# A change to a kernel

A Trainium2 kernel in raw Bass. Each change is traced through the code before it is run; then its result is given, and at the end why.

## The inputs

From the reference program:

~~~python
kernel_name = 'mk_adaln_ffn_d1_seqx_r4_e41378'
_drawn_inputs = setup_inputs
def setup_inputs(seed: int=0):
    np.random.seed(seed)
    _w = jnp.asarray
    def _rec_inputs():
        import jax
        import jax.numpy as jnp
        _rk = jax.random.key(seed)
        x = -7.109e-05 + 0.9999 * jax.random.normal(jax.random.fold_in(_rk, 1), (128, 64, 1024), jnp.float32)
        _lenS = 64 - jax.random.randint(jax.random.fold_in(_rk, 7), (128,), 0, max(1, 64 // 4) + 1, jnp.int32)
        _lenS2 = 64 - jax.random.randint(jax.random.fold_in(_rk, 8), (128,), 0, max(1, 64 // 4) + 1, jnp.int32)
        itok_B_0_15 = jax.random.randint(jax.random.fold_in(_rk, 11), (128,), 0, 16, jnp.int32)
        return (x, itok_B_0_15)
    x, itok_B_0_15 = _rec_inputs()
    def _L0_cond_setup():
        import jax, jax.numpy as jnp
        import numpy as np
        NUM_CONDITIONS = 16
        IN_CH = 64
        OUT_CH = 64
        B = 64
        T = 1024
        key = jax.random.key(seed)
        k_x, k_w, k_c = jax.random.split(key, 3)
        x = jax.random.normal(k_x, (B, IN_CH, T), dtype=jnp.float32)
        bound = float(np.sqrt(6.0 / IN_CH))
        weights = jax.random.uniform(k_w, (NUM_CONDITIONS, IN_CH, OUT_CH), dtype=jnp.float32, minval=-bound, maxval=bound)
        condition = jax.random.randint(k_c, (B,), 0, NUM_CONDITIONS, dtype=jnp.int64)
        return {'x': x, 'weights': weights, 'condition': condition}
    _L0_cond_all = _L0_cond_setup()
    _L0_cond_in = {k: v for k, v in _L0_cond_all.items() if k in ('weights',)}
    del _L0_cond_all
    def _L0_ffn_setup():
        import jax, jax.numpy as jnp
        import numpy as np
        FP8_MAX = 448.0
        EPS = 1e-12
        key = jax.random.key(seed)
        k1, k2 = jax.random.split(key)
        x = jax.random.normal(k1, (4, 512, 1024), dtype=jnp.float32)
        weight = jax.random.normal(k2, (1024, 1024), dtype=jnp.float32) * 0.02
        bias = jnp.zeros((1024,), dtype=jnp.float32)
        return {'x': x, 'weight': weight, 'bias': bias}
    _L0_ffn_all = _L0_ffn_setup()
    _L0_ffn_in = {k: v for k, v in _L0_ffn_all.items() if k in ('weight', 'bias')}
    del _L0_ffn_all
    return {'x': x, 'itok_B_0_15': itok_B_0_15, 'L0_cond_weights': _L0_cond_in['weights'], 'L0_ffn_weight': _L0_ffn_in['weight'], 'L0_ffn_bias': _L0_ffn_in['bias']}
def setup_inputs(seed=0):
    import zlib
    import numpy as np
    out = dict(_drawn_inputs(seed))
    spreads = {'L0_ffn_bias': (0.0, 0.1)}
    factors = {}
    for name, (base, spread) in spreads.items():
        noise = np.random.default_rng([zlib.crc32(name.encode()), seed]).standard_normal(out[name].shape)
        drawn = base * np.exp(spread * noise) if base else spread * noise
        out[name] = jnp.asarray(drawn.astype(out[name].dtype))
    for name, factor in factors.items():
        out[name] = (out[name] * factor).astype(out[name].dtype)
    return out
~~~

## The kernel

This version passes the check below.

~~~python
import concourse.bass as bass
from concourse import mybir
from contextlib import ExitStack
F32 = mybir.dt.float32
F16 = mybir.dt.float16
I16 = mybir.dt.int16
I32 = mybir.dt.int32
ALU = mybir.AluOpType
ACT = mybir.ActivationFunctionType
AX_X = mybir.AxisListType.X
P = 128
BANK = 512
Q_MAX = 448.0
EPS = 1e-12
RING = 8
SELS = 4
SLOTS = 49
TRANSIT = 5
HOLD = 6
def adaln_ffn_kernel(nc: bass.Bass, x, x_half, cond, cond_w, ffn_wt, ffn_b, out):
    B, C, T = x.shape
    D = C
    NCOND = cond_w.shape[1] // D
    _, O = ffn_wt.shape
    PAIRS = B * C // P
    TC = T // P
    HALVES = O // BANK
    GROUPS = PAIRS // SELS
    assert 2 * C == P and NCOND * D == T and T == 2 * BANK and O == HALVES * BANK and TC == 8 and PAIRS == 64
    x_rows = x.rearrange("b c t -> (b c) t")
    out_rows = out.rearrange("b c t -> (b c) t")
    LAST = PAIRS - RING
    PLACED = LAST - 3
    IN_PSUM = (PLACED, PLACED + 1, PAIRS - 1)
    LATE_SPILLS = (46, 47, 48, 49)
    spilled = [13, 17, 21, 22, 26, 29, 30, 33, 35, 38, 39, 42, *LATE_SPILLS]
    flipped = list(range(PLACED - 3, PLACED)) + list(range(LAST - 1, PAIRS - 2))
    copied = [p for p in range(PAIRS) if p not in IN_PSUM]
    kept = [p for p in copied if p not in spilled and p not in flipped]
    N_SPILL = len(spilled)
    assert len(kept) + len(flipped) + len(LATE_SPILLS) == SLOTS and not set(spilled) & set(flipped)
    def copies(p):
        return sum(k <= p for k in copied)
    LAST_SEL = 52
    FLIP_W = 5
    selected = list(range(LAST)) + [PAIRS - 1] + list(range(LAST, PAIRS - 1))
    W_AT = SLOTS - TC
    W_AT_PAIR = (1, 8, 9, 10, 14, 16, 17, 22)
    W_SCALE_AT = 33
    W_GROUP = 9
    def w_max_at(c):
        return 14 + 2 * c
    def w_clip_at(c):
        return 38 + 2 * c
    def w_free_at(c):
        return 38 + 4 * (c // 2)
    def place_first():
        free = [(0, slot, None) for slot in range(RING, W_AT)]
        free += [(w_free_at(c), W_AT + c, PAIRS + c) for c in range(TC)]
        slot_of, before = {}, {}
        for p in range(PLACED):
            taken = min((f for f in free if f[0] <= p), key=lambda f: f[:2])
            free.remove(taken)
            slot_of[p], before[p] = taken[1:]
            if p in spilled:
                free.append((p + HOLD, taken[1], p))
        return slot_of, before
    slot_of, before = place_first()
    def x_slot(p):
        return SLOTS if p == PAIRS - 1 else p % RING
    def y_slot(p):
        return slot_of[p] if p < PLACED else x_slot(p)
    def x_count(p):
        return p // RING + (p % RING > 0)
    order = [IN_PSUM[0], IN_PSUM[1], kept[0], IN_PSUM[2]] + kept[1:] + spilled
    for k, p in enumerate(flipped):
        order.insert(17 + 5 * k, p)
    flip_steps = [order.index(p) for p in flipped]
    IN_TURN = 3
    FLIP_ROUND = 8
    FLIP_TURN = 6
    FLIP_PLACE = 8
    BACKS = 12
    STORES = 16
    in_turn = [n for n in range(PAIRS) if n not in flip_steps]
    def rounds(n):
        return sum(k not in flip_steps for k in range(n + 1))
    BUFFERS = (0, 2, 3, 1)
    FEW = len(BUFFERS)
    def second_pass_slots():
        free, transfers, x_of, back_of, ready = [(-1.0, "spilled", p, y_slot(p)) for p in LATE_SPILLS], [], {}, {}, []
        for n, p in enumerate(order):
            if n in flip_steps:
                free.append((n + 1.0, "turned", n, y_slot(p)))
            elif p in kept and n != FLIP_PLACE:
                free.append((max(n - 1.6, 0.7), "y", n, y_slot(p)))
            transfers.append((n + 2.6, "store", n))
            ready.append((max(n - 7.0, -1.0), "x", n))
        ready += [(17.0 + 2.3 * j, "back", j) for j in range(N_SPILL)]
        for due, kind, n in sorted(ready):
            taken = min(free)
            free.remove(taken)
            at = max(due, taken[0])
            transfers.append((at, kind, n))
            if kind == "x":
                x_of[n] = taken[1:]
                free.append((max(at, n + 2.6) + 3.0, "result", n, taken[3]))
            else:
                back_of[n] = taken[1:]
                step = order.index(spilled[n])
                free.append((step - 1.6, "y", step, taken[3]))
        return x_of, back_of, [t[1:] for t in sorted(transfers)]
    x_of, back_of, transfers = second_pass_slots()
    def x_slot2(n):
        return x_of[n][2]
    def y_slot2(n):
        return back_of[spilled.index(order[n])][2] if order[n] in spilled else y_slot(order[n])
    LAST_PARTS = [slice(0, BANK), slice(BANK, BANK + BANK // 2), slice(BANK + BANK // 2, O)]
    FIRST_PIECES = [(0, 1), (1, 3), (3, TC)]
    with ExitStack() as ctx:
        def sb(name, shape, dt):
            return ctx.enter_context(nc.sbuf_tensor(name, shape, dt))
        def sem(name):
            return ctx.enter_context(nc.semaphore(name))
        slots = sb("slots", [P, SLOTS + 1, T], F32)
        w_qt = sb("w_qt", [P, TC, O], F16)
        w_sel = sb("w_sel", [P, SELS, P], F32)
        x_q = sb("x_q", [P, 2, T], I16)
        cond_in = sb("cond_in", [1, B], I32)
        w_max = sb("w_max", [P, TC], F32)
        y_max = sb("y_max", [P, PAIRS + 1], F32)
        part_max = sb("part_max", [P, 2], F32)
        all_max = sb("all_max", [P, 2], F32)
        scale = sb("scale", [P, 2], F32)
        scal = sb("scal", [P, 3], F32)
        y_dram = nc.dram_tensor("y_dram", [N_SPILL * P, T], F32)
        bias = slots[:, SLOTS, :]
        w_all = slots[:, SLOTS, :].rearrange("p (k d) -> p k d", k=NCOND)
        consts = x_q[:, :, :].rearrange("p b t -> p (b t)").bitcast(F32)
        ident = consts[:, 0:P]
        ones = consts[:, P:2 * P]
        cond_raw = consts[0:1, 2 * P:2 * P + B].bitcast(I32)
        q_places = [x_q[:, 0, :], x_q[:, 1, :], w_sel[:, :, :].rearrange("p q d -> p (q d)").bitcast(I16)]
        flip_place = slots[:, y_slot(order[FLIP_PLACE]), 0:BANK].bitcast(I16)
        w_pair = consts[:, 3 * P:(3 + FLIP_W) * P].rearrange("p (k d) -> p k d", k=FLIP_W)
        def x_q_of(n):
            return q_places[in_turn.index(n) % IN_TURN]
        def staged(k):
            return slots[:, y_slot2(flip_steps[k]), BANK:].bitcast(F16)
        def turned(k):
            return slots[:, y_slot2(flip_steps[k]), 0:BANK].bitcast(F16)
        def w_raw(c):
            return slots[:, W_AT + c, :]
        def w_int(c):
            return w_qt[:, c, :].bitcast(I16)
        ps = ctx.enter_context(nc.psum_tensor("ps", [P, 4, T], F32))
        last_quarter = ps[:, 0, 0:BANK // 2]
        max_rows = [ps[:, buf, 0:P] for buf in (2, 0)]
        unread = [ps[:, buf, BANK:] for buf in (2, 0)]
        def y_at(p):
            return ps[:, 2 + IN_PSUM.index(p) if p in IN_PSUM[:2] else p % 2, :]
        def product_at(n):
            return ps[:, BUFFERS[n % FEW], :]
        s_cond = sem("cond_ready")
        s_wcond = sem("cond_w_loaded")
        s_wload = [sem(f"w_loaded{c}") for c in range(TC)]
        s_xload = [sem(f"x_loaded{r}") for r in range(RING)]
        s_spill = [sem(f"y_spilled{r}") for r in range(TRANSIT)]
        s_xback = [sem(f"x_loaded_again{r}") for r in range(BACKS)]
        s_yback = [sem(f"y_back{r}") for r in range(4)]
        s_stored = [sem(f"out_stored{r}") for r in range(STORES)]
        s_zero = sem("consts_zeroed")
        s_ones = sem("ones_ready")
        s_const = sem("consts_ready")
        s_sel = sem("w_sel_ready")
        s_selfirst = sem("first_pairs_second_block_ready")
        s_bias = sem("bias_loaded")
        s_chain = sem("dve_chain")
        s_part = sem("max_of_each_partition")
        s_rows = sem("max_in_all_rows")
        s_scal = sem("scales_ready")
        s_wint = sem("w_rounded")
        s_wclip = sem("w_clipped")
        s_round = sem("y_rounded")
        s_biased = sem("x_plus_bias_ready")
        s_xq = sem("x_q_ready")
        s_xhalf = {p: [sem(f"x{p}_loaded{h}") for h in range(2)] for p in (0, PAIRS - 1)}
        s_yfirst = sem("last_y_first_half_done")
        s_rfirst = sem("first_pieces_rounded")
        s_xqfirst = sem("first_pieces_of_x_q_ready")
        s_copyfirst = sem("last_copy_first_half_done")
        s_flround = sem("flipped_y_rounded")
        s_flclip = sem("flipped_y_clipped")
        s_turned = [sem(f"flipped_y_turned{k}") for k in range(len(flipped))]
        s_warm = sem("array_kept_busy")
        s_y = sem("y_done")
        s_yred = sem("y_reduced")
        s_ycopy = sem("y_copied")
        s_main = sem("product_done")
        s_fin = sem("out_ready")
        block = ctx.enter_context(nc.Block())
        @block.sync
        def _(sp):
            def load_x(p):
                if p in s_xhalf:
                    for h in range(2):
                        half_t = slice(h * BANK, (h + 1) * BANK)
                        sp.dma_start(slots[:, x_slot(p), half_t], x_rows[p * P:(p + 1) * P, half_t]
                                     ).then_inc(s_xhalf[p][h], 16)
                    return
                rows = x_half[flipped.index(p)] if p in flipped else x_rows[p * P:(p + 1) * P, :]
                sp.dma_start(slots[:, x_slot(p), :], rows).then_inc(s_xload[x_slot(p)], 16)
            def spill(p):
                sp.wait_ge(s_ycopy, 2 + copies(p))
                j = spilled.index(p)
                sp.dma_start(y_dram[j * P:(j + 1) * P, :], slots[:, y_slot(p), :]).then_inc(s_spill[j % TRANSIT], 16)
            sp.dma_start(slots[0:C, SLOTS, :], cond_w).then_inc(s_wcond, 16)
            for p in range(RING):
                load_x(p)
            for p in range(LAST - 1):
                sp.wait_ge(s_y, RING + p + 1)
                load_x(p + RING)
                if p - 1 in spilled and p - 1 not in LATE_SPILLS:
                    spill(p - 1)
                if p in W_AT_PAIR:
                    c = W_AT_PAIR.index(p)
                    sp.dma_start(w_raw(c), ffn_wt[c * P:(c + 1) * P, :]).then_inc(s_wload[c], 16)
            def wait_for_slot(had):
                kind, m, _ = had
                if kind == "y":
                    sp.wait_ge(s_round, rounds(m))
                elif kind == "spilled":
                    j = spilled.index(m)
                    sp.wait_ge(s_yred, 2 + m + 1)
                    sp.wait_ge(s_spill[j % TRANSIT], 16 * (j // TRANSIT + 1))
                elif kind == "turned":
                    sp.wait_ge(s_main, 2 + m + 1)
                else:
                    sp.wait_ge(s_stored[m % STORES], 16 * (m // STORES + 1))
            def load_again(n):
                wait_for_slot(x_of[n])
                sp.dma_start(slots[:, x_slot2(n), :], x_rows[order[n] * P:(order[n] + 1) * P, :]
                             ).then_inc(s_xback[n % BACKS], 16)
            def store(n):
                sp.wait_ge(s_fin, FEW + n + 1)
                sp.dma_start(out_rows[order[n] * P:(order[n] + 1) * P, :], slots[:, x_slot2(n), :]
                             ).then_inc(s_stored[n % STORES], 16)
            def y_back(j):
                wait_for_slot(back_of[j])
                sp.dma_start(slots[:, back_of[j][2], :], y_dram[j * P:(j + 1) * P, :]).then_inc(s_yback[j % 4], 16)
            sp.wait_ge(s_sel, PAIRS)
            load_x(PAIRS - 1)
            for p in LATE_SPILLS:
                spill(p)
            for kind, n in transfers[:len(LATE_SPILLS)]:
                load_again(n)
            sp.wait_ge(s_y, RING + PAIRS)
            sp.dma_start(bias, ffn_b.rearrange("(a o) -> a o", a=1).broadcast_to([P, O])).then_inc(s_bias, 16)
            for kind, n in transfers[len(LATE_SPILLS):]:
                if kind == "x":
                    load_again(n)
                elif kind == "back":
                    y_back(n)
                elif n < PAIRS - 1:
                    store(n)
            for k, part in enumerate(LAST_PARTS):
                sp.wait_ge(s_fin, FEW + PAIRS + k)
                sp.dma_start(out_rows[order[PAIRS - 1] * P:(order[PAIRS - 1] + 1) * P, part],
                             slots[:, x_slot2(PAIRS - 1), part]).then_inc(s_stored[STORES - 1], 16)
            for r in range(STORES):
                sp.wait_ge(s_stored[r], 16 * (PAIRS // STORES + (r == STORES - 1) * (len(LAST_PARTS) - 1)))
        @block.gpsimd
        def _(pool):
            pool.memset(w_sel[:, :, :], 0.0).then_inc(s_zero, 1)
            pool.memset(ident, 0.0).then_inc(s_zero, 1)
            pool.wait_ge(s_zero, 2)
            pool.affine_select(out=ident, in_=ident, compare_op=ALU.not_equal, fill=1.0, base=0,
                               pattern=[[-1, P]], channel_multiplier=1).then_inc(s_const, 1)
            def place_w(p, h):
                cols = slice(h * D, (h + 1) * D)
                if p in flipped:
                    return slice(0, P), w_pair[:, flipped.index(p) % FLIP_W, cols]
                rows = slice(h * C, (h + 1) * C)
                return rows, w_sel[rows, p % SELS, cols]
            def indices(pairs):
                _, idx = nc.values_load_multi_w_load_instructions(
                    cond_in[0:1, bass.ds(pairs * 4, 4)], engines=[mybir.EngineType.Pool], min_val=0, max_val=NCOND - 1,
                    skip_runtime_bounds_check_because="cond_in is clamped to the table's range")
                return idx
            def take(p, idx, batches=range(2)):
                for h in batches:
                    rows, place = place_w(p, h)
                    last = pool.tensor_copy(place, w_all[rows, bass.ds(idx[2 * (p % 2) + h], 1), :]
                                            .rearrange("p a d -> p (a d)"))
                last.then_inc(s_sel, 1)
            def select(group, first=False, chunks=()):
                for q in range(SELS):
                    if q % 2 == 0:
                        idx = indices(group * (SELS // 2) + q // 2)
                    if first and q < 2:
                        pool.wait_ge(s_wcond, 16 + q)
                    pool.wait_ge(s_y, group * SELS + (RING - SELS + q + 1))
                    p = group * SELS + q
                    if chunks and (p in flipped) != (p - 1 in flipped):
                        pool.wait_ge(s_sel, p)
                    take(p if chunks else q, idx, range(1 if first and q == 0 else 2))
                    if chunks and q % 2 == 1:
                        pool.wait_ge(s_sel, group * SELS + q + 1)
                        if chunks[0] == 0 and q == 1:
                            pool.wait_ge(s_scal, 1)
                        round_w(chunks[q // 2])
                        pool.wait_ge(s_wint, 1 + chunks[q // 2] + 1)
            def round_w(c):
                pool.wait_ge(s_wint, 1 + c)
                pool.tensor_scalar(w_int(c), w_raw(c), scal[:, 0:1], 0.0, ALU.mult, ALU.add).then_inc(s_wint, 1)
            pool.wait_ge(s_const, 1)
            pool.wait_ge(s_cond, 17)
            select(0, first=True)
            with pool.Fori(1, W_GROUP) as group:
                select(group)
            pool.sem_inc(s_wint, 1)
            for k in range(TC // 2):
                select(W_GROUP + k, chunks=(2 * k, 2 * k + 1))
            for p in selected[LAST_SEL:]:
                idx = indices(p // 2)
                done = selected.index(p)
                if (p in flipped) != (selected[done - 1] in flipped):
                    pool.wait_ge(s_sel, done)
                if p in flipped:
                    k = flipped.index(p)
                    if k >= FLIP_W:
                        pool.wait_ge(s_y, RING + flipped[k - FLIP_W] + 1)
                else:
                    user = max(n for n in range(p) if n % SELS == p % SELS and n not in flipped)
                    pool.wait_ge(s_y, RING + user + 1)
                take(p, idx)
        @block.tensor
        def _(pe):
            pe.sem_inc(s_y, RING)
            pe.sem_inc(s_main, 2)
            def spread_max(col):
                pe.wait_ge(s_part, col + 1)
                pe.matmul(max_rows[col], part_max[:, col:col + 1].broadcast_to([P, P]), ident, start=True, stop=True
                          ).then_inc(s_rows, 1)
            def keep_busy(count):
                for _ in range(count):
                    last = pe.matmul(unread[1], w_qt[:, 0, 0:P], w_qt[:, 0, BANK:], start=True, stop=True)
                return last
            def y_of(p):
                pe.wait_ge(s_sel, selected.index(p) + 1)
                if p == 0:
                    pe.wait_ge(s_selfirst, 1)
                if p in copied or p == PAIRS - 1:
                    pe.wait_ge(s_ycopy, copies(p - 1) + 1)
                elif p == IN_PSUM[0]:
                    pe.wait_ge(s_scal, 1)
                if p not in s_xhalf:
                    pe.wait_ge(s_xload[x_slot(p)], 16 * x_count(p))
                if p in flipped:
                    for g in range(2):
                        for h in range(2):
                            rows, cols = slice(g * C, (g + 1) * C), slice(h * D, (h + 1) * D)
                            last = pe.matmul(y_at(p)[cols, g * BANK:(g + 1) * BANK], w_pair[rows, flipped.index(p) % FLIP_W, cols],
                                             slots[rows, x_slot(p), h * BANK:(h + 1) * BANK], start=True, stop=True,
                                             tile_position=(g * C, h * D))
                    last.then_inc(s_y, 1)
                    return
                for c in range(TC):
                    if p in s_xhalf and c % (TC // 2) == 0:
                        pe.wait_ge(s_xhalf[p][c // (TC // 2)], 16)
                    last = pe.matmul(y_at(p)[:, c * P:(c + 1) * P], slots[:, x_slot(p), c * P:(c + 1) * P],
                                     w_sel[:, p % SELS, :], start=True, stop=True)
                    if p == PAIRS - 1 and c == TC // 2 - 1:
                        last.then_inc(s_yfirst, 1)
                last.then_inc(s_y, 1)
            pe.wait_ge(s_ones, 1)
            for _ in range(9):
                pe.matmul(unread[0][:, 0:P], ones, ones, start=True, stop=True)
            pe.wait_ge(s_const, 1)
            for p in range(PAIRS - 1):
                if p == W_SCALE_AT:
                    spread_max(0)
                y_of(p)
            pe.wait_ge(s_wclip, TC)
            y_of(PAIRS - 1)
            pe.wait_ge(s_yred, 2 + PAIRS - 1)
            pe.wait_ge(s_copyfirst, 1)
            keep_busy(3)
            pe.wait_ge(s_ycopy, 2 + len(copied))
            spread_max(1)
            keep_busy(6).then_inc(s_warm, 1)
            def product_half(n, half, c, weights):
                half_out = slice(half * BANK, (half + 1) * BANK)
                return pe.matmul(product_at(n)[:, half_out], weights[:, c * P:(c + 1) * P].bitcast(F16),
                                 w_qt[:, c, half_out], start=(c == 0), stop=(c == TC - 1))
            def product_waits(n):
                pe.wait_ge(s_fin, n + 1)
                if n in flip_steps:
                    pe.wait_ge(s_turned[flip_steps.index(n)], 16)
                else:
                    pe.wait_ge(s_xq, rounds(n))
            def product(n):
                product_waits(n)
                weights = turned(flip_steps.index(n)) if n in flip_steps else x_q_of(n)
                for c in range(TC):
                    for half in range(HALVES):
                        last = product_half(n, half, c, weights)
                last.then_inc(s_main, 1)
            pe.wait_ge(s_warm, 1)
            for c in range(TC):
                for k, (first, end) in enumerate(FIRST_PIECES):
                    if c == first and end < TC:
                        pe.wait_ge(s_xqfirst, k + 1)
                    if c == first and end == TC:
                        pe.wait_ge(s_xq, 1)
                for half in range(HALVES):
                    last = product_half(0, half, c, x_q_of(0))
            last.then_inc(s_main, 1)
            for n in range(1, PAIRS - 1):
                product(n)
            product_waits(PAIRS - 1)
            for c in range(TC):
                last = product_half(PAIRS - 1, 0, c, x_q_of(PAIRS - 1))
            last.then_inc(s_main, 1)
            for part, bank in zip(LAST_PARTS[1:], (product_at(PAIRS - 1)[:, LAST_PARTS[1]], last_quarter)):
                if bank is last_quarter:
                    pe.wait_ge(s_fin, FEW + PAIRS - 3)
                for c in range(TC):
                    last = pe.matmul(bank, x_q_of(PAIRS - 1)[:, c * P:(c + 1) * P].bitcast(F16),
                                     w_qt[:, c, part], start=(c == 0), stop=(c == TC - 1))
                last.then_inc(s_main, 1)
        @block.scalar
        def _(act):
            act.dma_start(cond_raw, cond.rearrange("(a b) -> a b", a=1)).then_inc(s_cond, 16)
            act.sem_inc(s_ycopy, 2)
            for p in copied:
                slot = y_slot(p)
                gone = before.get(p)
                if gone in spilled:
                    j = spilled.index(gone)
                    act.wait_ge(s_spill[j % TRANSIT], 16 * (j // TRANSIT + 1))
                    act.wait_ge(s_yred, 2 + gone + 1)
                elif gone is not None:
                    act.wait_ge(s_wint, 1 + gone - PAIRS + 1)
                if p == copied[-1]:
                    act.wait_ge(s_yred, 2 + p + 1)
                else:
                    act.wait_ge(s_y, RING + p + 1)
                if p == copied[-1]:
                    act.activation(slots[:, slot, BANK:], y_at(p)[:, BANK:], ACT.Copy).then_inc(s_copyfirst, 1)
                    act.activation(slots[:, slot, 0:BANK], y_at(p)[:, 0:BANK], ACT.Copy).then_inc(s_ycopy, 1)
                else:
                    act.activation(slots[:, slot, :], y_at(p), ACT.Copy).then_inc(s_ycopy, 1)
            def round_y(n, y):
                i = in_turn.index(n)
                if i >= IN_TURN:
                    act.wait_ge(s_main, 2 + in_turn[i - IN_TURN] + 1)
                act.activation(x_q_of(n), y, ACT.Copy, scale=scal[:, 1:2]).then_inc(s_round, 1)
            act.wait_ge(s_scal, 2)
            for n in range(PAIRS):
                if n == 0:
                    for first, end in FIRST_PIECES:
                        piece = slice(first * P, end * P)
                        act.activation(x_q[:, 0, piece], y_at(order[0])[:, piece], ACT.Copy, scale=scal[:, 1:2]
                                       ).then_inc(s_round if end == TC else s_rfirst, 1)
                elif order[n] in IN_PSUM:
                    round_y(n, y_at(order[n]))
                elif n not in flip_steps:
                    if order[n] in spilled:
                        j = spilled.index(order[n])
                        act.wait_ge(s_yback[j % 4], 16 * (j // 4 + 1))
                    round_y(n, slots[:, y_slot2(n), :])
                if n + FLIP_ROUND in flip_steps:
                    k = flip_steps.index(n + FLIP_ROUND)
                    act.wait_ge(s_round, rounds(FLIP_PLACE))
                    if k > 0:
                        act.wait_ge(s_flclip, k)
                    act.activation(flip_place, slots[:, y_slot2(flip_steps[k]), :], ACT.Copy, scale=scal[:, 1:2]
                                   ).then_inc(s_flround, 1)
                if n + FLIP_TURN in flip_steps:
                    k = flip_steps.index(n + FLIP_TURN)
                    act.wait_ge(s_flclip, k + 1)
                    act.dma_start_transpose(turned(k).rearrange("p (c q) -> p c q", c=TC), staged(k)).then_inc(s_turned[k], 16)
        @block.vector
        def _(dve):
            done = [0]
            def link(ins):
                done[0] += 1
                ins.then_inc(s_chain, 1)
                dve.wait_ge(s_chain, done[0])
            def scales(col):
                dve.wait_ge(s_rows, col + 1)
                link(dve.tensor_reduce(all_max[:, col:col + 1], max_rows[col], axis=AX_X, op=ALU.max))
                link(dve.tensor_scalar(scale[:, col:col + 1], all_max[:, col:col + 1], 1.0 / Q_MAX, EPS,
                                       ALU.mult, ALU.max))
                dve.reciprocal(scal[:, col:col + 1], scale[:, col:col + 1]).then_inc(s_scal, 1)
            dve.memset(ones, 1.0).then_inc(s_ones, 1)
            dve.sem_inc(s_yred, 2)
            dve.sem_inc(s_fin, FEW)
            dve.wait_ge(s_cond, 16)
            dve.tensor_scalar(cond_in[:, :], cond_raw, 0.0, float(NCOND - 1), ALU.max, ALU.min).then_inc(s_cond, 1)
            dve.wait_ge(s_cond, 17)
            _, idx = nc.values_load_multi_w_load_instructions(
                cond_in[0:1, 0:2], engines=[mybir.EngineType.DVE], min_val=0, max_val=NCOND - 1,
                skip_runtime_bounds_check_because="cond_in is clamped to the table's range")
            dve.wait_ge(s_zero, 2)
            dve.wait_ge(s_wcond, 16)
            dve.tensor_copy(w_sel[C:P, 0, D:P], w_all[0:C, bass.ds(idx[1], 1), :].rearrange("p a d -> p (a d)")
                            ).then_inc(s_selfirst, 1)
            dve.tensor_copy(slots[C:P, SLOTS, :], slots[0:C, SLOTS, :]).then_inc(s_wcond, 1)
            def reduce_y(p, y):
                dve.tensor_reduce(y_max[:, p:p + 1], y, axis=AX_X, op=ALU.max, apply_absolute_value=True
                                  ).then_inc(s_yred, 1)
            for p in range(PAIRS - 1):
                if p in copied[:-1]:
                    dve.wait_ge(s_ycopy, 2 + copies(p))
                    reduce_y(p, slots[:, y_slot(p), :])
                else:
                    dve.wait_ge(s_y, RING + p + 1)
                    reduce_y(p, y_at(p))
                for c in range(TC):
                    if w_max_at(c) == p:
                        dve.wait_ge(s_wload[c], 16)
                        link(dve.tensor_reduce(w_max[:, c:c + 1], w_raw(c), axis=AX_X, op=ALU.max,
                                               apply_absolute_value=True))
                if p == w_max_at(TC):
                    dve.tensor_reduce(part_max[:, 0:1], w_max[:, :], axis=AX_X, op=ALU.max).then_inc(s_part, 1)
                if p == W_SCALE_AT - 1:
                    scales(0)
                for c in range(TC):
                    if w_clip_at(c) == p:
                        dve.wait_ge(s_wint, 1 + c + 1)
                        dve.tensor_scalar(w_qt[:, c, :], w_int(c), -Q_MAX, Q_MAX, ALU.max, ALU.min
                                          ).then_inc(s_wclip, 1)
            p = IN_PSUM[-1]
            for h in range(2):
                if h == 0:
                    dve.wait_ge(s_yfirst, 1)
                else:
                    dve.wait_ge(s_y, RING + p + 1)
                dve.tensor_reduce(y_max[:, p + h:p + h + 1], y_at(p)[:, h * BANK:(h + 1) * BANK], axis=AX_X,
                                  op=ALU.max, apply_absolute_value=True).then_inc(s_yred, 1)
            dve.wait_ge(s_yred, 2 + PAIRS + 1)
            dve.tensor_reduce(part_max[:, 1:2], y_max[:, :], axis=AX_X, op=ALU.max).then_inc(s_part, 1)
            scales(1)
            dve.tensor_tensor(scal[:, 2:3], scale[:, 0:1], scale[:, 1:2], ALU.mult).then_inc(s_scal, 1)
            dve.wait_ge(s_scal, 3)
            def clip(n):
                if n not in flip_steps:
                    dve.wait_ge(s_round, rounds(n))
                    dve.tensor_scalar(x_q_of(n).bitcast(F16), x_q_of(n), -Q_MAX, Q_MAX, ALU.max, ALU.min
                                      ).then_inc(s_xq, 1)
                if n + FLIP_ROUND in flip_steps:
                    k = flip_steps.index(n + FLIP_ROUND)
                    dve.wait_ge(s_flround, k + 1)
                    dve.tensor_scalar(staged(k), flip_place, -Q_MAX, Q_MAX, ALU.max, ALU.min).then_inc(s_flclip, 1)
            def add_bias(n):
                dve.wait_ge(s_xback[n % BACKS], 16 * (n // BACKS + 1))
                xn = slots[:, x_slot2(n), :]
                dve.tensor_tensor(xn, xn, bias, ALU.add).then_inc(s_biased, 1)
            def finish(n, part=slice(0, O), more=0, product=None):
                dve.wait_ge(s_main, n + 3 + more)
                dve.wait_ge(s_biased, n + 1)
                xn = slots[:, x_slot2(n), part]
                product = product_at(n)[:, part] if product is None else product
                dve.scalar_tensor_tensor(xn, product, scal[:, 2:3], xn, ALU.mult, ALU.add).then_inc(s_fin, 1)
            for k, (first, end) in enumerate(FIRST_PIECES):
                piece = slice(first * P, end * P)
                if end == TC:
                    dve.wait_ge(s_round, 1)
                else:
                    dve.wait_ge(s_rfirst, k + 1)
                dve.tensor_scalar(x_q[:, 0, piece].bitcast(F16), x_q[:, 0, piece], -Q_MAX, Q_MAX, ALU.max, ALU.min
                                  ).then_inc(s_xq if end == TC else s_xqfirst, 1)
            for n in range(1, FEW):
                clip(n)
            dve.wait_ge(s_bias, 16)
            LATE = 3
            for n in range(PAIRS - 1):
                if n < LATE:
                    clip(n + 4)
                    add_bias(n)
                    finish(n)
                    continue
                if n == LATE:
                    add_bias(n)
                elif n + 3 < PAIRS:
                    clip(n + 3)
                finish(n)
                if n < PAIRS - 3:
                    add_bias(n + 1)
                elif n == PAIRS - 3:
                    add_bias(PAIRS - 2)
                    add_bias(PAIRS - 1)
            for k, part in enumerate(LAST_PARTS):
                finish(PAIRS - 1, part, k, last_quarter if k == 2 else None)
def kernel(x, itok_B_0_15, L0_cond_weights, L0_ffn_weight, L0_ffn_bias):
    import numpy as np
    import concourse.bacc as bacc
    from concourse.bass_utils import run_bass_kernel_spmd
    by_c = np.asarray(L0_cond_weights).transpose(1, 0, 2).reshape(L0_cond_weights.shape[1], -1)
    pairs = np.asarray(x).reshape(-1, 2, x.shape[1], 2, x.shape[2] // 2)[[50, 51, 52, 55, 56, 57, 58, 59, 60, 61]]
    x_half = pairs.transpose(0, 3, 2, 1, 4).reshape(len(pairs), 2 * x.shape[1], x.shape[2])
    inputs = {"x": x, "x_half": x_half, "cond": itok_B_0_15, "cond_w": by_c,
              "ffn_wt": np.asarray(L0_ffn_weight).T, "ffn_b": L0_ffn_bias}
    nc = bacc.Bacc("TRN2", target_bir_lowering=False, num_devices=1, dynamic_dma_scratch_size=512)
    arrays, args = {}, []
    for name, a in inputs.items():
        a = np.ascontiguousarray(a)
        arrays[f"in_{name}"] = a
        args.append(nc.dram_tensor(f"in_{name}", a.shape, mybir.dt.from_np(a.dtype), kind="ExternalInput").ap())
    out = nc.dram_tensor("out", arrays["in_x"].shape, F32, kind="ExternalOutput").ap()
    adaln_ffn_kernel(nc, *args, out)
    result = run_bass_kernel_spmd(nc, [arrays], core_ids=[0])
    return result.results[0]["out"]
~~~

## The check

Each version is built for the chip and then run in the instruction-level simulator with its race detector on. The run must end, and the outputs must be finite and agree with the reference within bounds. A version can fail by a data race, a semaphore race, a deadlock, NaN or inf, wrong values, a read of memory that it has not written, or a refusal by the build. The simulator fills memory that was never written with NaN and refuses most reads of bytes that still belong to an earlier tile. The race detector takes semaphore waits and drains, with what follows from them, as order. Queue order serves between TensorE's matmuls and transposes, except in the row-tile case below; on another engine it does not order a compute instruction's write after an earlier compute instruction's read, whatever the distance. It also counts as data races, when nothing orders them, two engines on one PSUM bank and 32-partition quadrant, reads included; two matmuls from different row tiles of one tiling mode into one bank and quadrant; and two Pool instructions in which different Q7 cores both read or both write the same 16 partitions, the cores being counted from each operand's start partition. A wait on an engine's compute instruction covers its earlier compute instructions. Most reads of SBUF or PSUM bytes last written under another tensor's name are refused, padding included.

## Change 1, to the kernel above

~~~diff
--- before.py
+++ after.py
@@ -94,7 +94,6 @@
                 free.append((n + 1.0, "turned", n, y_slot(p)))
             elif p in kept and n != FLIP_PLACE:
                 free.append((max(n - 1.6, 0.7), "y", n, y_slot(p)))
-            transfers.append((n + 2.6, "store", n))
             ready.append((max(n - 7.0, -1.0), "x", n))
         ready += [(17.0 + 2.3 * j, "back", j) for j in range(N_SPILL)]
         for due, kind, n in sorted(ready):
@@ -241,10 +240,6 @@
                 wait_for_slot(x_of[n])
                 sp.dma_start(slots[:, x_slot2(n), :], x_rows[order[n] * P:(order[n] + 1) * P, :]
                              ).then_inc(s_xback[n % BACKS], 16)
-            def store(n):
-                sp.wait_ge(s_fin, FEW + n + 1)
-                sp.dma_start(out_rows[order[n] * P:(order[n] + 1) * P, :], slots[:, x_slot2(n), :]
-                             ).then_inc(s_stored[n % STORES], 16)
             def y_back(j):
                 wait_for_slot(back_of[j])
                 sp.dma_start(slots[:, back_of[j][2], :], y_dram[j * P:(j + 1) * P, :]).then_inc(s_yback[j % 4], 16)
@@ -259,10 +254,8 @@
             for kind, n in transfers[len(LATE_SPILLS):]:
                 if kind == "x":
                     load_again(n)
-                elif kind == "back":
+                else:
                     y_back(n)
-                elif n < PAIRS - 1:
-                    store(n)
             for k, part in enumerate(LAST_PARTS):
                 sp.wait_ge(s_fin, FEW + PAIRS + k)
                 sp.dma_start(out_rows[order[PAIRS - 1] * P:(order[PAIRS - 1] + 1) * P, part],
@@ -456,6 +449,10 @@
                 if i >= IN_TURN:
                     act.wait_ge(s_main, 2 + in_turn[i - IN_TURN] + 1)
                 act.activation(x_q_of(n), y, ACT.Copy, scale=scal[:, 1:2]).then_inc(s_round, 1)
+            def store(n):
+                act.wait_ge(s_fin, FEW + n + 1)
+                act.dma_start(out_rows[order[n] * P:(order[n] + 1) * P, :], slots[:, x_slot2(n), :]
+                              ).then_inc(s_stored[n % STORES], 16)
             act.wait_ge(s_scal, 2)
             for n in range(PAIRS):
                 if n == 0:
@@ -481,6 +478,10 @@
                     k = flip_steps.index(n + FLIP_TURN)
                     act.wait_ge(s_flclip, k + 1)
                     act.dma_start_transpose(turned(k).rearrange("p (c q) -> p c q", c=TC), staged(k)).then_inc(s_turned[k], 16)
+                if n >= FEW:
+                    store(n - FEW)
+            for n in range(PAIRS - FEW, PAIRS - 1):
+                store(n)
         @block.vector
         def _(dve):
             done = [0]
~~~

### Trace

1. Hunks in order.
- `second_pass_slots`: `transfers` loses its "store" entries. `free`, `x_of` and `back_of` are untouched.
- SP: `store` is removed, with its wait on `s_fin` and its increment of `s_stored`.
- SP loop: the branch is now `load_again` or `y_back`.
- ACT: a new `store(n)` waits `s_fin >= FEW + n + 1`, reads `slots[:, x_slot2(n), :]`, writes `out_rows` and increments `s_stored[n % STORES]`.
- ACT loop: `store(n - FEW)` runs at the end of step n>=4, and 60, 61, 62 run after the loop.

2. Is the list head still four loads? SP issues `transfers[:len(LATE_SPILLS)]` as `load_again(n)` before the bias load. x0..x3 take the four (-1.0, "spilled") slots. x4 takes y of step 2 at 0.7. The first four entries are x0..x3, as before (the earliest store stood at 2.6). The `else` branch sees only "back".

3. Store coverage. ACT steps 4..63 store 0..59, and the tail stores 60..62. SP keeps the three parts of 63. `s_stored[r]` for r<15 gets four stores, 64. For r=15, stores 15, 31 and 47 give 48 and the parts give 48, total 96 = 16*(4+2). The final SP waits are met exactly.

4. The order is needed: spilled steps and flips. `len(kept)` is 35 and `len(flipped)` is 10, so `flip_steps` is 17, 22, ..., 62. The spilled pairs fall on steps 44-46, 48-51, 53-56, 58-61 and 63.

5. Can ACT block itself? Step 4: `round_y(4)` is issued, then `store(0)` waits s_fin 5. DVE at n=0 does `clip(4)`, `add_bias(0)`, `finish(0)`. `clip(4)` needs rounds(4), already issued. Step 6: `store(2)` needs `finish(2)`, which follows `clip(6)`; `round_y(6)` precedes it. Step 7: `finish(3)` has no clip. Step 8: `store(4)` needs `clip(7)`, rounded at step 7. Generally `store(n-4)` needs `clip(n-1)`, whose rounding and whose possible `s_flround` part both belong to ACT step n-1.

6. Flips under the same question. At step 17, `store(13)` needs `clip(16)`. Product 17 needs `s_turned[0]`, issued at step 11 after `s_flclip >= 1`. That clip is part of `clip(9)`, in DVE loop 6, after `finish(5)`, which needs `clip(8)`. ACT has issued rounds 8 and 9 and flround 0 before step 11. The last flip, 62, is turned at step 56, and `finish(62)` is wanted only in the tail. Step 63: `store(59)` needs `clip(62)`, which has no rounding of its own. `store(60)` needs `clip(63)`, rounded at step 63. No internal cycle exists.

7. Can SP hold back an x load that ACT's new wait needs? x5 waits for round(4), issued before `store(0)`. x6 waits for round(5), after `store(0)`, which needs x0 only. x7 waits for round(6), after `store(1)`. x8 waits for round(7), after `store(2)`. x9 waits for `s_stored[0]`, that is store 0, at step 4. x10 takes result 1, x11 takes y of step 9, which needs `finish(4)` and x4. Every one of these needs an x already issued.

8. Middle and end. Freed slots come about two per step, demand is 1 to 1.43, so the oldest free slot lags more and more. The 28th free slot is result 10 and x26 takes it. The 57th is result 24, taken by x46. The 77th is result 34, taken by x60. All these waits concern steps far behind. A "turned" wait for step m needs `finish(m-4)` and the transpose that ACT issues at step m-6. The backs are due at 17+2.3j, the last at 51.5 for step 63, and j=0 at 17 for step 44, so the yback waits of ACT are fed. No cycle between SP and ACT.

9. Data in the slot. `store(n)` waits for `s_fin` reaching FEW+n+1, the increment of `finish(n)`, the last writer. The next writer waits on `s_stored[m % STORES]` through the "result" entry. Reuse for "y" waits `s_round`, "turned" waits `s_main`. None relied on SP having issued stores. The Trainium skill's DMA page does not order two DMAs by queue, and here the semaphores do the ordering. Spilled data in y_dram: ACT's `s_spill` waits precede `s_round`, and the late spills are waited for by x0..x3, all before the first back.

10. Semaphore sharing. Result 12 is taken by back 2, after x28 was issued, so ACT's store 28 on `s_stored[12]` is no longer placed after SP's wait. Can store 28 meet the wait for 16? The DMA page warns about two DMAs in flight on one semaphore. Store 28 waits for finish 28, sixteen finishes later, but no completion wait of store 12 is shown in between. The passing version has the same shape: in its list store 50 stands at 52.6 and the wait for result 34, on the same semaphore, at 53.0. Both increments come from one issuing queue there and again here, so the checker's acceptance carries over.

11. `s_xback`: the removed SP stores also put `add_bias(n)` before load n+12. Now x46 can be issued near ACT step 31 while `add_bias(34)` has not waited. Its wait is `16 * (34 // 12 + 1)` = 48, load 46 raises the count to 64. Load 34 was issued earlier on the same SP queue. `s_yback` in the unchanged code is the same form: backs 0, 4, 8, 12 are all issued before ACT's first wait for 16 at step 44, with no completion wait between them. That evidence shows that increments from one queue are taken in issue order by this check. This closes less firmly than the rest.

12. `s_stored[15]` now has two issuing queues. The waits inside the transfers are for results 15 and 31 at most, since the 80 demands reach about result 36. SP issues the parts after those waits, and the final wait asks for the full 96, so no subset can meet it.

13. Operand legality. ACT may issue an HWDGE copy of F32 to F32 without a cast. Beside the transposes, which remain on ACT alone, ordinary DMAs need nothing according to the DMA page.

14. Weighing. Deadlock and data order close by counts. The riskiest new access is ACT's store read of the result slot, closed by `act.wait_ge(s_fin, FEW + n + 1)` and by the "result" wait on `s_stored`. The residual doubt is a semaphore race on `s_xback` or `s_stored`, where ordering now rests on the one-queue treatment. The forecast is a pass.

Verdict before the run: it passes the check (chance of passing: 77 in 100).

### Result

The version failed with a semaphore race.

~~~text
SemaphoreRace: SP (I-266) increments semaphore 133:x_loaded_again10 from 16 to 32 and is not ordered after DVE (I-3991)'s wait for it >= 16, which can be met by SP (I-242) (incremented it to 16) and also by this update: on hardware the wait may pass after either.
~~~

## Trying a fix

Step 11 raised it but trusted queue order: load 22 raises `x_loaded_again10` to 32, unordered after `add_bias(10)`'s wait for 16, since SP's `store(10)` wait went. Each reuse must follow the earlier completion. `s_stored` (step 10) and `s_yback` risk the same; waiting on the semaphore itself adds no cycle.

~~~diff
--- before.py
+++ after.py
@@ -239,8 +239,12 @@
             def load_again(n):
                 wait_for_slot(x_of[n])
+                if n >= BACKS:
+                    sp.wait_ge(s_xback[n % BACKS], 16 * (n // BACKS))
                 sp.dma_start(slots[:, x_slot2(n), :], x_rows[order[n] * P:(order[n] + 1) * P, :]
                              ).then_inc(s_xback[n % BACKS], 16)
             def y_back(j):
                 wait_for_slot(back_of[j])
+                if j >= 4:
+                    sp.wait_ge(s_yback[j % 4], 16 * (j // 4))
                 sp.dma_start(slots[:, back_of[j][2], :], y_dram[j * P:(j + 1) * P, :]).then_inc(s_yback[j % 4], 16)
             sp.wait_ge(s_sel, PAIRS)
@@ -452,4 +456,6 @@
             def store(n):
                 act.wait_ge(s_fin, FEW + n + 1)
+                if n >= STORES:
+                    act.wait_ge(s_stored[n % STORES], 16 * (n // STORES))
                 act.dma_start(out_rows[order[n] * P:(order[n] + 1) * P, :], slots[:, x_slot2(n), :]
                               ).then_inc(s_stored[n % STORES], 16)
~~~

Load 22 now follows the completion of load 10, which the DVE wait counted, and the same holds for every reuse of `s_xback` and `s_yback` and for ACT's reuses of `s_stored`. Each new wait concerns a DMA that its own engine issued earlier, so no deadlock arises. The parts of step 63 follow ACT's wait for 32 through `s_round` and `s_fin`. The remaining risk is another order, of data or slots, that the removed SP waits supplied. Chance of passing: 88 in 100.

The patched version passed the check.

The pass confirms that ordering each reuse of `s_xback` after the counted load removes the reported race; the stores stay on ACT. The patched version was not run on a chip. The hunks for `s_yback` and `s_stored` were not run alone, so their need is unproven and they may add order beyond it. SP and ACT may now stop for their own earlier transfers. "Each reuse must follow the earlier completion" is too strict: following the wait is also safe.

## Why change 1 failed

For a wait for at least a count, a later increment is safe if ordered after the wait or after the increments it counted. The Trainium skill's page on DMA gives the reason: two DMAs in flight can fill the count between them. Before the change, `store(12)` (14.6) stood ahead of x22 (15.0), and its `s_fin` wait supplied that order. A chip could be harmed, though twelve loads of distance make it unlikely.

The trace in hindsight. Step 11 reached the right place: "the removed SP stores also put `add_bias(n)` before load n+12". It then closed it because "Load 34 was issued earlier on the same SP queue" and by analogy with `s_yback`. Issue order on a queue is not completion order. Step 11 is also wrong that backs 0, 4, 8 and 12 are all issued before ACT's wait at step 44: in the passing list back 12 stands at 44.6, behind store 41 (43.6), whose `finish(41)` follows `clip(44)` and so that wait.

Running the x slots on from x11, where step 7 stopped, gives x21 the y slot of step 14 and x22 that of result 7. ACT reaches `round_y(14)` after `store(9)`, so SP is sure of `finish(9)` only, while `add_bias(10)` comes after it. Loads 12 to 21 are still covered by such waits.

Step 10 leaned on the same one-queue argument, which closes nothing by itself. Step 14 named the doubt about `s_xback` but ranked it below a pass.

To carry over. When blocking stores leave a queue that also issues loads on rotating semaphores, recompute for each reuse what still orders the next increment after the earlier consumer's wait, or after the completion which that wait counted. Same-queue issue replaces neither.
